# A change to a kernel

A Trainium2 kernel in raw Bass. Each change is traced through the code before it is run; then its result is given, and at the end why.

## The inputs

From the reference program:

~~~python
kernel_name = 'mk_gnn_resnorm_d1_gnn_r8_119b18'
_drawn_inputs = setup_inputs
def setup_inputs(seed: int=0):
    np.random.seed(seed)
    _w = jnp.asarray
    def _rec_inputs():
        import jax
        import jax.numpy as jnp
        _gk = jax.random.key(seed)
        x = -0.0003713 + 1 * jax.random.normal(jax.random.fold_in(_gk, 1), (12500, 128), jnp.float32)
        _s = jax.random.randint(jax.random.fold_in(_gk, 2), (100000,), 0, 12500, jnp.int32)
        _d = jax.random.randint(jax.random.fold_in(_gk, 3), (100000,), 0, 12500, jnp.int32)
        _loop = jnp.arange(12500, dtype=jnp.int32)
        src = jnp.concatenate([_s, _d, _loop])
        dst = jnp.concatenate([_d, _s, _loop])
        _o = jnp.argsort(dst, stable=True)
        src = src[_o]
        dst = dst[_o]
        edge_type_8 = jax.random.randint(jax.random.fold_in(_gk, 12), (212500,), 0, 8, jnp.int32)
        return (x, src, dst, edge_type_8)
    x, src, dst, edge_type_8 = _rec_inputs()
    def _L0_gnn_setup():
        import jax, jax.numpy as jnp
        import numpy as np
        N_NODES = 12500
        N_EDGES = 75000
        HID = 128
        N_ETYPES = 8
        key = jax.random.key(seed)
        ks = jax.random.split(key, 10)
        s = 1.0 / np.sqrt(HID)
        return {'h': jax.random.normal(ks[0], (N_NODES, HID), dtype=jnp.float32), 'edge_index': jax.random.randint(ks[1], (2, N_EDGES), 0, N_NODES, dtype=jnp.int64), 'edge_type': jax.random.randint(ks[2], (N_EDGES,), 0, N_ETYPES, dtype=jnp.int64), 'message_W': jax.random.uniform(ks[3], (N_ETYPES, HID, HID), jnp.float32, -s, s), 'message_b': jax.random.uniform(ks[4], (N_ETYPES, HID), jnp.float32, -s, s), 'gru_w_ih': jax.random.uniform(ks[5], (3 * HID, HID), jnp.float32, -s, s), 'gru_w_hh': jax.random.uniform(ks[6], (3 * HID, HID), jnp.float32, -s, s), 'gru_b_ih': jax.random.uniform(ks[7], (3 * HID,), jnp.float32, -s, s), 'gru_b_hh': jax.random.uniform(ks[8], (3 * HID,), jnp.float32, -s, s)}
    _L0_gnn_all = _L0_gnn_setup()
    _L0_gnn_in = {k: v for k, v in _L0_gnn_all.items() if k in ('message_W', 'message_b', 'gru_w_ih', 'gru_w_hh', 'gru_b_ih', 'gru_b_hh')}
    del _L0_gnn_all
    return {'x': x, 'src': src, 'dst': dst, 'edge_type_8': edge_type_8, 'L0_gnn_message_W': _L0_gnn_in['message_W'], 'L0_gnn_message_b': _L0_gnn_in['message_b'], 'L0_gnn_gru_w_ih': _L0_gnn_in['gru_w_ih'], 'L0_gnn_gru_w_hh': _L0_gnn_in['gru_w_hh'], 'L0_gnn_gru_b_ih': _L0_gnn_in['gru_b_ih'], 'L0_gnn_gru_b_hh': _L0_gnn_in['gru_b_hh']}
def setup_inputs(seed=0):
    import zlib
    import numpy as np
    out = dict(_drawn_inputs(seed))
    spreads = {}
    factors = {'L0_gnn_gru_b_ih': 4.308, 'L0_gnn_gru_b_hh': 5.666}
    for name, (base, spread) in spreads.items():
        noise = np.random.default_rng([zlib.crc32(name.encode()), seed]).standard_normal(out[name].shape)
        drawn = base * np.exp(spread * noise) if base else spread * noise
        out[name] = jnp.asarray(drawn.astype(out[name].dtype))
    for name, factor in factors.items():
        out[name] = (out[name] * factor).astype(out[name].dtype)
    return out
~~~

## The kernel

This version passes the check below. Parts that the changes do not touch are left out, as marked.

~~~python
from contextlib import ExitStack
import concourse.bass as bass
from concourse import mybir
P = 128
F32 = mybir.dt.float32
BF16 = mybir.dt.bfloat16
I32 = mybir.dt.int32
ALU = mybir.AluOpType
ACT = mybir.ActivationFunctionType
AX = mybir.AxisListType.X
EPS = 1e-5
NEWTON = 3
def gnn_kernel(nc, x, src, dst, etype, w_msg, b_msg, w_ih, w_hh, b_ih, b_hh, out):
    ds = bass.ds
    NODES, HID = x.shape
    EDGES = src.shape[0]
    TYPES = w_msg.shape[0]
# ... lines 18 to 20 left out
    SPAN = 16
    CODES = SPAN * TYPES
    WINDOW = 64
    LAG = 2
    EARLY = 10
# ... lines 26 to 71 left out
    APPLIED = 3 * WINDOW
    TURNED = APPLIED + HID
    acc = nc.dram_tensor("message_rows", (ACC_ROWS, HID), F32, kind="Internal").ap()
    ctx = ExitStack()
    with ctx:
# ... lines 77 to 89 left out
        sums_room = sb("sums_room", [P, TYPES * TURNED])
# ... lines 91 to 128 left out
        earlier = sb("earlier", [P, P])
        iota_i = sb("iota_i", [P, CODES], I32)
        iota_f = sb("iota_f", [P, CODES])
# ... lines 132 to 156 left out
        onehot = [sb(f"onehot{c}", [P, n, CODES]) for c, n in enumerate(EARLY_GROUPS)]
        counts = sb("counts", [P, 3, WINDOW])
        messages_T = sb("messages_T", [P, ACC_ROWS])
        loops = sb("loops", [2 * TYPES, P], BF16)
        def sets(name, cols, dt=F32):
            return [sb(f"{name}{s}", [P, cols], dt) for s in range(2)]
        x_next = sb("x_next", [P, HID])
        x_turned = sb("x_turned", [P, P])
        x_T = sb("x_T", [P, P])
        messages = sb("messages", [P, P])
        x_tile = sets("x_tile", HID)
        out_tile = sets("out_tile", HID)
        t_y = sets("t_y", HID)
        rz = sets("rz", 2 * HID)
        t_rh = sets("t_rh", HID)
        t_pre = sets("t_pre", HID)
        t_n = sets("t_n", HID)
        t_d = sets("t_d", HID)
        t_zd = sets("t_zd", HID)
        t_h = sets("t_h", HID)
        stats = sets("stats", nc.vector.BN_STATS_DIM)
        mean_var = sets("mean_var", nc.vector.BN_AGGR_DIM)
        var_eps = sets("var_eps", 1)
        half_bits = sets("half_bits", 1, I32)
        root_a = sets("root_a", 1)
        root_b = sets("root_b", 1)
        rstd = sets("rstd", 1)
        G_COLS = BLOCKS * P
        g_src_T, g_type_T, g_dst_T, g_raw_f = [work[:, n * G_COLS:(n + 1) * G_COLS].bitcast(F32) for n in range(4)]
        g_raw = work[:, 3 * G_COLS:4 * G_COLS].rearrange("p (b e) -> p b e", e=P)
        g_square = [onehot[0][:, k, :] for k in range(EARLY_GROUPS[0])]
        g_idx = sb("g_idx", [P, 1], I32)
        g_col = sb("g_col", [P, 1])
        g_wide = g_square[0]
        g_types = sb("g_types", [P, TYPES])
        g_rows = t_h[1]
        g_rows_T = g_square[1]
        g_same = g_square[2]
        g_before = g_square[3]
        g_n = sb("g_n", [P, 1])
        g_first = sb("g_first", [P, 1])
        g_rise = sb("g_rise", [P, 1])
        g_row = sb("g_row", [P, 1], I32)
        g_msg = g_square[4]
        g_sum = g_square[5]
        g_acc = t_zd[1]
        agg = [pb(f"agg{c}") for c in range(3)]
        cnt = pb("cnt")
        codes = pb("codes")
# ... lines 206 to 212 stand in the diff
        early_dst_in = sem("early_dst_in")
        early_type_in = sem("early_type_in")
        first_in = sem("first_in")
        dst_in = sem("dst_in")
        src_in = sem("src_in")
        type_in = sem("type_in")
        weights_in = sem("weights_in")
        consts = sem("consts")
        zeroed = sem("zeroed")
        prep = sem("prep")
        packing = sem("packing")
        src_f_ready = sem("src_f_ready")
        type_f_ready = sem("type_f_ready")
        src_turned = sem("src_turned")
        src_ready = sem("src_ready")
        rel_ready = sem("rel_ready")
        turned = sem("turned")
        turned_copied = sem("turned_copied")
        bias_steps = sem("bias_steps")
        bias_split = sem("bias_split")
        bias_in = sem("bias_in")
        banks_zero = sem("banks_zero")
        messages_zero = sem("messages_zero")
        offset_ready = sem("offset_ready")
        codes_ready = sem("codes_ready")
        early_ready = sem("early_ready")
        bad_ready = sem("bad_ready")
        bad_summed = sem("bad_summed")
        fits_ready = sem("fits_ready")
        next_ready = sem("next_ready")
        carried = sem("carried")
        words_ready = sem("words_ready")
        rel_words_ready = sem("rel_words_ready")
        fields_ready = sem("fields_ready")
        fields_turned = sem("fields_turned")
        fields_copied = sem("fields_copied")
        tiles_first_ready = sem("tiles_first_ready")
        tiles_first_in = sem("tiles_first_in")
        packed_code_ready = sem("packed_code_ready")
        packed_offset_ready = sem("packed_offset_ready")
        loops_zero = sem("loops_zero")
        spread_ready = sem("spread_ready")
        gathered = [sem(f"gathered{k}") for k in range(EARLY_ROUND)]
        gathered_second = [sem(f"gathered_second{k}") for k in range(EARLY_ROUND)]
        idx_ready = [sem(f"idx_ready{c}") for c in range(3)]
        masks_ready = [sem(f"masks_ready{c}") for c in range(3)]
# ... lines 259 to 264 left out
        counts_copied = sem("counts_copied")
        applied = sem("applied")
        window_added = [sem(f"window_added{c}") for c in range(2)]
        added = sem("added")
# ... lines 269 to 273 left out
        x_in = sem("x_in")
        x_tile_in = sem("x_tile_in")
        last_x_tile_in = sem("last_x_tile_in")
        xt_ready = sem("xt_ready")
        x_turned_ready = sem("x_turned_ready")
        x_T_ready = sem("x_T_ready")
        messages_ready = sem("messages_ready")
# ... lines 281 to 346 left out
        def since(r, first):
            return not isinstance(r, int) or r >= first
# ... lines 349 to 359 left out
        def wait_used(engine, semaphore, count):
            if not (isinstance(count, int) and count == 0):
                engine.wait_ge(semaphore, count)
        @block.sync
        def _(sp):
# ... lines 365 to 408 left out
            def load_x(j, n=P):
                wait_used(sp, xt_ready, j)
# ... lines 411 to 421 left out
            def round_(r):
                load_x(r)
                store_out(r - LAG - 1)
                load_x_tile(r - LAG)
            flag = load_flag(sp)
            with sp.If(flag):
# ... lines 428 to 437 left out
                for r in range(LAG + 1, EARLY - 1):
# ... lines 439 to 448 left out
                store_out(last - LAG - 1)
                load_x_tile(last - LAG)
                store_out(last - LAG)
# ... lines 452 to 485 left out
        def _(pool):
            nc.gpsimd.memset(ident[:], 0.0).then_inc(consts, 1)
            nc.gpsimd.memset(ones[:], 1.0).then_inc(consts, 1)
            nc.gpsimd.iota(iota_i[:], pattern=[[1, CODES]], base=0, channel_multiplier=0).then_inc(consts, 1)
            nc.gpsimd.iota(bound[:], pattern=[[P, EARLY]], base=-P * (LAG - 1), channel_multiplier=0).then_inc(consts, 1)
            nc.gpsimd.iota(row_bound[:], pattern=[[4 * P // ROUND, 3]], base=P * (EARLY - LAG + 1),
# ... lines 492 to 552 left out
        def _(act):
# ... lines 554 to 556 left out
            copy(src_f[:, 0, :], src_e[:, 0, :]).then_inc(src_f_ready, 1)
            act.wait_ge(src_turned, 1)
            copy(src_T[:, 0:EARLY_ROUND], turn[:, 0:EARLY_ROUND]).then_inc(src_ready, 1)
            copy(src_T[:, EARLY_ROUND:P], turn[:, EARLY_ROUND:P]).then_inc(src_ready, 1)
            with nc.allow_non_contiguous_dma(reason="the first dst of every early edge tile, once"):
                act.dma_start(first_early[0:1, :],
                              dst[0:EARLY_EDGES:P].rearrange("(p e) -> p e", p=1)).then_inc(first_in, 16)
            extra = EARLY_TILES - P
            act.wait_ge(early_src_in, 16)
            copy(src_f[0:extra, 1, :], src_e[0:extra, 1, :]).then_inc(src_f_ready, 1)
            act.wait_ge(src_turned, 2)
            copy(src_T[:, P:EARLY_TILES], agg[0][:, 0:extra]).then_inc(src_ready, 1)
            act.wait_ge(early_type_in, 32)
            copy(type_f[:, 0, :], type_e[:, 0, :])
            copy(type_f[0:extra, 1, :], type_e[0:extra, 1, :]).then_inc(type_f_ready, 1)
            act.wait_ge(turned, 1)
            copy(rel_T[:, 0:EARLY_TILES], agg[1][:, 0:EARLY_TILES]).then_inc(turned_copied, 1)
            act.wait_ge(turned, 2)
            copy(kinds_T[:, 0:EARLY_TILES, 0], agg[2][:, 0:EARLY_TILES]).then_inc(turned_copied, 1)
            act.wait_ge(zeroed, 1)
            for a in range(1, len(LOTS) - 1):
                n = (LOTS[a + 1] - LOTS[a]) // P
                copy(messages_T[:, LOTS[a]:LOTS[a + 1]].rearrange("p (n w) -> p n w", w=P),
                     zeros_f[:, 0:P].unsqueeze(1).broadcast_to([P, n, P])).then_inc(messages_zero, 1)
            act.wait_ge(turned, 3)
            copy(w_ih_T[:, :], gates[:, 0:GATE]).then_inc(turned_copied, 1)
            act.wait_ge(turned, 4)
            copy(w_hh_T[:, :], msg[:, 0:GATE]).then_inc(turned_copied, 1)
            def zero_sums(c):
                return copy(agg[c][:, :], zeros_f[:, :])
            def zero_counts():
                return copy(cnt[:, 0:3 * WINDOW], zeros_f[:, 0:3 * WINDOW])
            def next_indices(r, c, n, start):
                copy(idx[:, start:start + n], src_T[:, ds(column(r, start), n)]).then_inc(idx_ready[c], 1)
            def copy_sums(r, c):
                act.wait_ge(tiles_done[c], r + 1)
                wait_used(act, applied, r)
                read = copy(sums[:, :, c * WINDOW:(c + 1) * WINDOW], agg[c][:, :].rearrange("p (n t) -> p t n", t=TYPES))
                if isinstance(r, int) and r == LAST:
                    read.then_inc(sums_copied[c], 1)
                else:
                    read.then_inc(sums_read[c], 1)
                    act.wait_ge(sums_read[c], r + 1)
                    zero_sums(c).then_inc(sums_copied[c], 1)
            def copy_counts(r):
                act.wait_ge(counted, r + 1)
                wait_used(act, applied, r)
# ... lines 604 to 609 stand in the diff
                act.wait_ge(x_turned_ready, j + 1)
# ... lines 611 to 617 stand in the diff
                    act.wait_ge(loop_x_ready[1], j - (EARLY - 1))
                copy(x_turned[:, :], xt).then_inc(x_turned_ready, 1)
            def copy_loops(r):
                act.wait_ge(loops_added, r - (EARLY - 2))
                if since(r, EARLY + 1):
                    act.wait_ge(spread_done[1], r - EARLY)
                copy(loops[:, :], loops_T[:, ds((r - 1) * P, P)]).then_inc(loops_ready, 1)
            def copy_messages(j, nodes_added):
                act.wait_ge(*nodes_added)
                wait_used(act, gates_ready, j)
                copy(messages[:, :], messages_T[:, ds(j * P, P)]).then_inc(messages_ready, 1)
            def finish_rz(j):
                s = of(j)
                act.wait_ge(gates_ready, j + 1)
                if not s:
                    wait_used(act, zd_ready, j)
                nc.scalar.activation(rz[s][:, :], gates[:, 0:2 * HID], ACT.Sigmoid).then_inc(rz_ready, 1)
            def finish_n(j):
                s = of(j)
                act.wait_ge(pre_ready, j + 1)
                if not s:
                    wait_used(act, h_ready, j)
                nc.scalar.activation(t_n[s][:, :], t_pre[s][:, :], ACT.Tanh).then_inc(n_ready, 1)
            def fields_as_floats(r):
                for n, name in ((0, "src"), (2, "type"), (3, "next_kind")):
                    act.wait_ge(packing, AT[name])
                    copy(part(n).bitcast(F32)[:, 0:ROW_SLOTS], part(n)[:, 0:ROW_SLOTS]).then_inc(fields_ready, 1)
            def copy_field(n):
                field, chunk = divmod(n, CHUNKS)
                END = EARLY_TILES + PACKED_TILES
                act.wait_ge(fields_turned, n + 1)
                to = (src_T[:, EARLY_TILES:END], rel_T[:, EARLY_TILES:END],
                      kinds_T[:, EARLY_TILES:END, 0], kinds_T[:, EARLY_TILES:END, 1])[field]
# ... lines 651 to 658 stand in the diff
                for c, _, _ in groups(r):
                    copy_sums(r, c)
                    if since(r, EARLY - 1):
# ... lines 662 to 686 stand in the diff
                finish_n(r - LAG)
                copy_sums(r, 0)
                finish_rz(r - 1)
                finish_n(r - 1)
            flag = load_flag(act)
            with act.If(flag):
                act.wait_ge(turned_copied, N_TURNED)
                for c in range(3):
                    zero_sums(c)
                zero_counts().then_inc(banks_zero, 1)
                each_round(act, round_)
                last_round()
            with act.Else():
                for n, (a, b0, nb) in enumerate(G_TURNS):
                    if b0 == 0:
                        act.wait_ge(g_raw_in, 48 * (a + 1))
                        copy(g_raw_f[:, :], work[:, 3 * G_COLS:4 * G_COLS]).then_inc(g_raw_f_ready, 1)
                    act.wait_ge(g_turned, n + 1)
                    copy((g_src_T, g_type_T, g_dst_T)[a][:, b0 * P:(b0 + nb) * P],
                         agg[n % 3][:, 0:nb * P]).then_inc(g_turned_copied, 1)
                with act.Fori(0, EDGE_TILES) as i:
                    act.wait_ge(g_xt_ready, i + 1)
                    copy(g_rows_T[:, :], agg[0][:, 0:P]).then_inc(g_xt_copied, 1)
                    act.wait_ge(g_sum_ready, i + 1)
                    copy(g_sum[:, :], msg[:, 0:HID]).then_inc(g_sum_copied, 1)
                with act.Fori(0, NODE_TILES) as j:
                    act.wait_ge(g_acc_turned, j + 1)
                    copy(messages_T[:, ds(j * P, P)], agg[0][:, 0:P]).then_inc(g_acc_copied, 1)
                def finish(j):
                    act.wait_ge(xt_ready, j + 1)
                    wait_used(act, gates_ready, j)
                    copy(x_T[:, :], xt).then_inc(x_T_ready, 1)
                    copy_messages(j, (g_acc_copied, NODE_TILES))
                    finish_rz(j)
                    finish_n(j)
                each_node_tile(act, finish)
        @block.vector
        def _(dve):
            steps = [0]
            def step(ins):
                steps[0] += 1
                ins.then_inc(prep, 1)
                dve.wait_ge(prep, steps[0])
            def pack(name, make, width=6 * PIECE, size=PIECE, one_by_one=False):
                base = AT[name] - 6
                for i in range(6):
# ... lines 733 to 825 left out
            nc.vector.tensor_copy(codes[:, 0:CODES], iota_f[:, :]).then_inc(codes_ready, 1)
# ... lines 827 to 831 left out
            step(nc.vector.tensor_reduce(bad_sum[0:1, 0:1], cnt[0:1, 0:N_BAD], AX, ALU.add))
# ... lines 833 to 850 left out
            def small_masks(r):
                wait_used(dve, counted, r)
                for c, n, start in groups(r):
                    cols = ds(column(r, start), n)
                    nc.vector.tensor_tensor(
                        node_mask[c][:, 0:n, :], rel_T[:, cols].unsqueeze(2).broadcast_to([P, n, SPAN]),
                        codes[:, 0:SPAN].unsqueeze(1).broadcast_to([P, n, SPAN]), ALU.is_equal)
                    nc.vector.tensor_tensor(
                        type_mask[c][:, 0:n, 0:2 * TYPES].rearrange("p n (a t) -> p n a t", t=TYPES),
                        kinds_T[:, cols, :].unsqueeze(3).broadcast_to([P, n, 2, TYPES]),
                        codes[:, 0:TYPES].unsqueeze(1).unsqueeze(1).broadcast_to([P, n, 2, TYPES]),
                        ALU.is_equal).then_inc(masks_ready[c], 1)
            def make_onehot(r, c):
                n, start = (EARLY_GROUPS[c], EARLY_START[c]) if early(r) else (GROUPS[c], START[c])
                wait_used(dve, tiles_done[c], r)
                nc.vector.tensor_tensor(
                    onehot[c][:, 0:n, :], code_T[:, ds(column(r, start), n)].unsqueeze(2).broadcast_to([P, n, CODES]),
                    codes[:, 0:CODES].unsqueeze(1).broadcast_to([P, n, CODES]),
                    ALU.is_equal).then_inc(onehot_ready[c], 1)
# ... lines 870 to 875 left out
            def add_messages(r, bank):
                nodes = first_nodes(r)
                dve.wait_ge(applied, r + 1)
                for c, node in enumerate(nodes):
                    ins = nc.vector.tensor_tensor(messages_T[:, ds(node, WINDOW)], messages_T[:, ds(node, WINDOW)],
                                                  bank[:, c * WINDOW:(c + 1) * WINDOW], ALU.add)
                    if c < len(nodes) - 1:
                        ins.then_inc(window_added[c], 1)
                        dve.wait_ge(window_added[c], r + 1)
                ins.then_inc(added, 1)
            def add_loops(r):
                nodes = first_nodes(r)
                dve.wait_ge(counts_copied, r + 1)
# ... lines 889 to 895 left out
            def loop_x(j, h):
                dve.wait_ge(x_turned_ready, j + 1)
                dve.wait_ge(spread_done[h], j - (EARLY - 2))
                dve.wait_ge(applied, j + 1)
                nc.vector.tensor_tensor(
                    sums[:, 4 * h:4 * h + 4, APPLIED:TURNED], turn[:, :].rearrange("p (t n) -> p t n", t=4),
                    x_turned[:, :].unsqueeze(1).broadcast_to([P, 4, P]), ALU.mult).then_inc(loop_x_ready[h], 1)
            def make_messages(j, due):
                dve.wait_ge(added, due)
                dve.wait_ge(applied, due)
                dve.wait_ge(gates_ready, j)
                nc.vector.tensor_tensor(messages[:, :], messages_T[:, ds(j * P, P)], msg[:, APPLIED:TURNED],
                                        ALU.add).then_inc(messages_ready, 1)
# ... lines 909 to 936 left out
            def finish_out(j):
                s = of(j)
                dve.wait_ge(n_ready, j + 1)
                if s:
                    dve.wait_ge(last_x_tile_in, 16)
                else:
                    dve.wait_ge(x_tile_in, (j + 1) * 16)
                nc.vector.tensor_tensor(t_d[s][:, :], x_tile[s][:, :], t_n[s][:, :], ALU.subtract).then_inc(d_ready, 1)
                dve.wait_ge(d_ready, j + 1)
                nc.vector.tensor_tensor(t_zd[s][:, :], t_d[s][:, :], rz[s][:, HID:2 * HID], ALU.mult).then_inc(zd_ready, 1)
                dve.wait_ge(zd_ready, j + 1)
                nc.vector.tensor_tensor(t_h[s][:, :], t_zd[s][:, :], t_n[s][:, :], ALU.add).then_inc(h_ready, 1)
                dve.wait_ge(h_ready, j + 1)
                nc.vector.tensor_tensor(t_y[s][:, :], t_h[s][:, :], x_tile[s][:, :], ALU.add).then_inc(y_ready, 1)
                dve.wait_ge(y_ready, j + 1)
                nc.vector.bn_stats(stats[s][:, :], t_y[s][:, :]).then_inc(stats_ready, 1)
                dve.wait_ge(fits_ready, 1)
                dve.wait_ge(stats_ready, j + 1)
                nc.vector.bn_aggr(mean_var[s][:, :], stats[s][:, :]).then_inc(mv_ready, 1)
                dve.wait_ge(mv_ready, j + 1)
                inverse_root(j)
                dve.wait_ge(root_steps, j * ROOT_STEPS + ROOT_STEPS)
                if not s:
                    wait_used(dve, out_stored, j * 16)
                nc.vector.tensor_scalar(out_tile[s][:, :], t_y[s][:, :], mean_var[s][:, 0:1], rstd[s][:, 0:1],
                                        ALU.subtract, ALU.mult).then_inc(out_ready, 1)
            def finish(j):
                finish_pre(j)
                finish_out(j)
# ... lines 966 to 998 left out
                pack_slots("next_kind", lambda i, a, b: nc.vector.tensor_scalar(
                    part(3)[:, a:b], word_row[:, a:b], SRC_BITS + TYPE_BITS, (1 << NEXT_BITS) - 1,
                    ALU.logical_shift_right, ALU.bitwise_and))
                pack_slots("shifts", lambda i, a, b: nc.vector.tensor_scalar(
                    shift_words[:, a:b], word_row[:, a:b], SHIFT, None, ALU.logical_shift_right))
            def take_nodes():
                pack_slots("rel", lambda i, a, b: nc.vector.tensor_tensor(
                    rel_words[:, a:b].rearrange("r (k e) -> r k e", e=P), shift_words[:, a:b].rearrange("r (k e) -> r k e", e=P),
                    shift_words[:, a:b:P].unsqueeze(2).broadcast_to([ROWS, (b - a) // P, P]), ALU.subtract))
                nc.vector.tensor_scalar(row_tiles_first[0:ROWS, :], shift_words[:, 0:ROW_SLOTS:P], row_first[0:ROWS, 0:1], None,
                                        ALU.add).then_inc(tiles_first_ready, 1)
                step(nc.vector.tensor_scalar(row_void[0:ROWS, :], iota_f[0:ROWS, 0:P], row_over[0:ROWS, 0:1], 1000.0,
                                             ALU.is_ge, ALU.mult))
                dve.wait_ge(packing, AT["rel"])
                over = rel_words[:, ROW_SLOTS - P:ROW_SLOTS]
                nc.vector.tensor_tensor(over, over, row_void[0:ROWS, :], ALU.add).then_inc(rel_words_ready, 1)
            def number_packed():
                dve.wait_ge(fields_copied, FIELDS * CHUNKS)
                for a in range(EARLY_TILES, TILES, 2 * P):
                    cols = slice(a, min(a + 2 * P, TILES))
                    last = nc.vector.scalar_tensor_tensor(out=code_T[:, cols], in0=rel_T[:, cols], scalar=float(TYPES),
                                                          in1=kinds_T[:, cols, 0], op0=ALU.mult, op1=ALU.add)
                last.then_inc(packed_code_ready, 1)
                dve.wait_ge(tiles_first_in, 16)
                first = first_packed[0:1, :].rearrange("p (i k) -> p i k", k=ROUND)
                off = offset_packed[0:1, :].rearrange("p (i k) -> p i k", k=ROUND)
                for a, n in zip(START, GROUPS):
                    last = nc.vector.tensor_tensor(off[:, :, a:a + n], first[:, :, a:a + n],
                                                   first[:, :, a:a + 1].broadcast_to([1, PACKED_COLS // ROUND, n]), ALU.subtract)
                last.then_inc(packed_offset_ready, 1)
                dve.wait_ge(packed_code_ready, 1)
            def prepare(r):
                if r == 1:
                    dve.wait_ge(type_in, ROW_DMAS * 16)
                    take_shifts()
                elif r == 2:
                    make_words()
                elif 3 <= r <= 5:
                    move_words(2 * r - 6)
                    move_words(2 * r - 5)
                elif r == 6:
                    move_words(6)
                    take_src()
                elif r == 7:
                    take_fields()
                    take_nodes()
                elif r == EARLY - 1:
# ... lines 1046 to 1069 stand in the diff
                if not since(r, EARLY):
                    prepare(r)
                small_masks(r + 1)
                make_onehot(r + 1, 0)
            def last_round():
                r = LAST
                finish_pre(r - LAG - 1)
                add_loops(r)
                add_messages(r - 1, msg)
                make_messages(r - LAG, r)
                loop_x(r - 1, 0)
                loop_x(r - 1, 1)
                finish_out(r - LAG - 1)
                finish_pre(r - LAG)
                finish_out(r - LAG)
                add_messages(r, agg[1])
                make_messages(r - 1, r + 1)
                finish_pre(r - 1)
                finish_out(r - 1)
            flag = load_flag(dve)
            with dve.If(flag):
                dve.wait_ge(turned_copied, 2)
                nc.vector.scalar_tensor_tensor(out=code_T[:, 0:EARLY_TILES], in0=rel_T[:, 0:EARLY_TILES], scalar=float(TYPES),
                                               in1=kinds_T[:, 0:EARLY_TILES, 0], op0=ALU.mult, op1=ALU.add).then_inc(early_ready, 1)
                dve.wait_ge(codes_ready, 1)
                small_masks(0)
                dve.wait_ge(early_ready, 1)
                make_onehot(0, 0)
                zero_first_lot()
                dve.wait_ge(messages_zero, N_MESSAGES_ZERO)
                each_round(dve, round_)
                last_round()
            with dve.Else():
                zero_first_lot()
                dve.wait_ge(type_in, ROW_DMAS * 16)
                for a, value in enumerate((0, 0, PAD_ROW)):
                    if a > 0:
                        dve.wait_ge(g_turned_copied, a * (len(G_TURNS) // 3))
                    nc.vector.memset(g_raw[:, BLOCKS - 1, :], value).then_inc(g_pad, 1)
                for k in range(TYPES):
                    dve.wait_ge(gathered_second[k], 16)
                nc.vector.memset(b_wide[:, :], 0.0).then_inc(g_bias_zero, 1)
                split_bias()
                dve.wait_ge(codes_ready, 1)
                dve.wait_ge(g_turned_copied, len(G_TURNS))
                STEPS = 6 + TYPES
                with dve.Fori(0, EDGE_TILES) as i:
# ... lines 1117 to 1137 left out
                    for t in range(1, TYPES):
                        bank = agg[2] if t < 4 else cnt
# ... lines 1140 to 1150 left out
        def _(pe):
# ... lines 1152 to 1165 left out
            nc.tensor.matmul(cnt[:, 0:N_BAD], ones[:, :], bad[:, :], start=True, stop=True).then_inc(bad_summed, 1)
            pe.wait_ge(weights_in, N_WEIGHTS * 16)
            for bank, w in ((gates, w_ih_rows), (msg, w_hh_rows)):
                for a in range(3):
                    last = nc.tensor.transpose(bank[:, a * P:(a + 1) * P], w[:, a, :], ident[:, :])
                last.then_inc(turned, 1)
            pe.wait_ge(turned_copied, N_TURNED)
            pe.wait_ge(zeroed, N_ZEROED)
            pe.wait_ge(offset_ready, 1)
            def offsets(r):
                if isinstance(r, int) and r == EARLY:
                    pe.wait_ge(packed_offset_ready, 1)
                offs = []
                for c, n, start in groups(r):
                    values = offset_early if early(r) else offset_packed
                    a = column(r, start) if early(r) else packed(r, start)
                    _, group = nc.values_load_multi_w_load_instructions(
                        values[0:1, ds(a, n)], engines=[pe.engine], min_val=0, max_val=WINDOW - SPAN,
                        skip_runtime_bounds_check_because="checked on the chip before this path is taken")
                    offs.append(group)
                return offs
            def count_tiles(r, offs):
                if isinstance(r, int) and r == 0:
                    pe.wait_ge(banks_zero, 1)
                else:
                    pe.wait_ge(counts_copied, r)
                for c, n, start in groups(r):
                    pe.wait_ge(masks_ready[c], r + 1)
                    for k in range(n):
                        last = nc.tensor.matmul(cnt[:, ds(offs[c][k] + c * WINDOW, SPAN)], type_mask[c][:, k, :],
                                                node_mask[c][:, k, :], start=False, stop=True, skip_group_check=True)
                last.then_inc(counted, 1)
            def sum_tiles(r, c, offs):
                _, n, start = groups(r)[c]
                if not (isinstance(r, int) and r == 0):
                    pe.wait_ge(sums_copied[c], r)
                pe.wait_ge(onehot_ready[c], r + 1)
                second = isinstance(r, int) and r == 1
                for k in range(n):
                    if second:
                        pe.wait_ge(gathered_second[start + k], 16)
                    elif not since(r, 1):
                        pe.wait_ge(gathered[start + k], 16)
                    else:
                        pe.wait_ge(gathered[start + k], r * 16)
                    last = nc.tensor.matmul(agg[c][:, ds(offs[c][k] * TYPES, CODES)],
                                            (rows_second if second else rows)[:, start + k, :],
                                            onehot[c][:, k, :], start=False, stop=True, skip_group_check=True)
                last.then_inc(tiles_done[c], 1)
# ... lines 1215 to 1221 stand in the diff
                loops_too = since(r, EARLY)
                pe.wait_ge(sums_copied[2], r + 1)
                pe.wait_ge(counts_copied, r + 1)
                wait_used(pe, added, r)
                if loops_too:
                    wait_loops(r)
                cols = TURNED if loops_too else APPLIED
                for t in range(TYPES):
                    nc.tensor.matmul(msg[:, 0:cols], w_type[:, t, :], sums[:, t, 0:cols], start=t == 0, stop=False,
                                     skip_group_check=True)
                nc.tensor.matmul(msg[:, 0:APPLIED], b_type[:, :], counts[:, :, :].rearrange("p c n -> p (c n)"),
# ... lines 1233 to 1242 stand in the diff
                if h == 1:
                    pe.wait_ge(loop_x_ready[0], r - (EARLY - 1))
                elif isinstance(r, int) and r == EARLY:
                    pe.wait_ge(spread_ready, 1)
                    pe.wait_ge(fields_copied, FIELDS * CHUNKS)
                else:
                    pe.wait_ge(loop_x_ready[1], r - EARLY)
                for t in range(4):
                    last = nc.tensor.matmul(turn[:, t * P:(t + 1) * P], spread[:, 4 * h + t, :], loops[:, :], start=True, stop=True)
                last.then_inc(spread_done[h], 1)
            def gates_from_x(j):
                wait_used(pe, pre_ready, j)
                if isinstance(j, int) and j == 0:
                    pe.wait_ge(bias_in, PARTS * 16)
                pe.wait_ge(x_T_ready, j + 1)
                nc.tensor.matmul(gates[:, :], rows012[:, :], bias_parts[:, :], start=True, stop=False)
                nc.tensor.matmul(gates[:, 0:2 * HID], x_T[:, :], w_hh_T[:, 0:2 * HID], start=False, stop=False)
                nc.tensor.matmul(gates[:, 3 * HID:4 * HID], x_T[:, :], w_hh_T[:, 2 * HID:GATE], start=False, stop=False)
            def gates_from_messages(j):
                pe.wait_ge(messages_ready, j + 1)
                nc.tensor.matmul(gates[:, 0:GATE], messages[:, :], w_ih_T[:, :], start=False, stop=True).then_inc(gates_ready, 1)
            def make_gates(j):
                gates_from_x(j)
                gates_from_messages(j)
            def turn_field(n):
                field, chunk = divmod(n, CHUNKS)
                if field == 1:
                    pe.wait_ge(rel_words_ready, 1)
                else:
                    pe.wait_ge(fields_ready, (1, 0, 2, 3)[field])
                wait_used(pe, fields_copied, n)
                words = (src_words, rel_words, type_words, next_words)[field]
                for k in range(4):
                    a = (4 * chunk + k) * P
                    last = nc.tensor.transpose(turn[:, k * ROWS:(k + 1) * ROWS], words[:, a:a + P], ident[0:ROWS, 0:ROWS])
                last.then_inc(fields_turned, 1)
            def round_(r):
# ... lines 1280 to 1292 stand in the diff
                    make_gates(r - LAG)
            def last_round():
# ... lines 1295 to 1302 stand in the diff
                wait_loops(r)
                for t in range(TYPES):
                    nc.tensor.matmul(msg[:, APPLIED:TURNED], w_type[:, t, :], sums[:, t, APPLIED:TURNED],
                                     start=t == 0, stop=t == TYPES - 1)
                sum_tiles(r, 0, offs)
                gates_from_x(r - 1)
                pe.wait_ge(counts_copied, r + 1)
                pe.wait_ge(sums_copied[0], r + 1)
                pe.wait_ge(sums_copied[1], r)
                nc.tensor.matmul(agg[1][:, 0:WINDOW], b_type[:, :], counts[:, 0, :], start=True, stop=False)
                for t in range(TYPES):
                    last = nc.tensor.matmul(agg[1][:, 0:WINDOW], w_type[:, t, :], sums[:, t, 0:WINDOW],
                                            start=False, stop=t == TYPES - 1)
                last.then_inc(applied, 1)
                gates_from_messages(r - 1)
            flag = load_flag(pe)
            with pe.If(flag):
                each_round(pe, round_)
                last_round()
            with pe.Else():
                for n, (a, b0, nb) in enumerate(G_TURNS):
                    if b0 == 0:
                        pe.wait_ge(g_raw_f_ready, a + 1)
                    if n >= 3:
                        pe.wait_ge(g_turned_copied, n - 2)
                    for b in range(nb):
                        last = nc.tensor.transpose(agg[n % 3][:, b * P:(b + 1) * P],
                                                   g_raw_f[:, (b0 + b) * P:(b0 + b + 1) * P], ident[:, :])
                    last.then_inc(g_turned, 1)
                pe.wait_ge(g_turned_copied, len(G_TURNS))
                pe.wait_ge(g_bias_in, 16)
                with pe.Fori(0, EDGE_TILES) as i:
                    pe.wait_ge(g_wide_ready, i + 1)
                    nc.tensor.transpose(agg[1][:, 0:P], g_wide[:, :], ident[:, :])
                    pe.wait_ge(g_gathered, (i + 1) * 16)
                    nc.tensor.transpose(agg[0][:, 0:P], g_rows[:, :], ident[:, :]).then_inc(g_xt_ready, 1)
                    pe.wait_ge(g_xt_copied, i + 1)
                    for h, bank in enumerate((agg[2], cnt)):
                        cols = slice(h * 4 * HID, (h + 1) * 4 * HID)
                        nc.tensor.matmul(bank[:, :], row0[:, :], b_wide[:, cols], start=True, stop=False)
                        last = nc.tensor.matmul(bank[:, :], g_rows_T[:, :],
                                                w_type[:, 4 * h:4 * h + 4, :].rearrange("p t d -> p (t d)"),
                                                start=False, stop=True)
                    last.then_inc(g_prod_ready, 1)
                    pe.wait_ge(g_msg_ready, i + 1)
                    nc.tensor.matmul(msg[:, 0:HID], g_same[:, :], g_msg[:, :], start=True, stop=True).then_inc(g_sum_ready, 1)
                def turn_acc(j):
# ... lines 1350 to 1354 left out
                def finish(j):
                    pe.wait_ge(x_in, (j + 1) * 16)
                    wait_used(pe, x_T_ready, j)
                    nc.tensor.transpose(xt, x_next[:, :], ident[:, :]).then_inc(xt_ready, 1)
# ... lines 1359 to 1377 left out
~~~

## The check

Each version is built for the chip and then run in the instruction-level simulator with its race detector on. The run must end, and the outputs must be finite and agree with the reference within bounds. A version can fail by a data race, a semaphore race, a deadlock, NaN or inf, wrong values, a read of memory that it has not written, or a refusal by the build. The simulator fills memory that was never written with NaN and refuses most reads of bytes that still belong to an earlier tile. The race detector takes semaphore waits and drains, with what follows from them, as order. Queue order serves between TensorE's matmuls and transposes, except in the row-tile case below; on another engine it does not order a compute instruction's write after an earlier compute instruction's read, whatever the distance. It also counts as data races, when nothing orders them, two engines on one PSUM bank and 32-partition quadrant, reads included; two matmuls from different row tiles of one tiling mode into one bank and quadrant; and two Pool instructions in which different Q7 cores both read or both write the same 16 partitions, the cores being counted from each operand's start partition. A wait on an engine's compute instruction covers its earlier compute instructions. Most reads of SBUF or PSUM bytes last written under another tensor's name are refused, padding included.

## Change 1, to the kernel above

~~~diff
--- before.py
+++ after.py
@@ -206,7 +206,7 @@
         msg = pb("msg")
         gates = pb("gates")
         turn = pb("turn")
-        xt = msg[:, TURNED:TURNED + P]
+        xt = cnt[:, 3 * P:4 * P]
         filled = sem("filled")
         src0_in = sem("src0_in")
         early_src_in = sem("early_src_in")
@@ -604,6 +604,8 @@
                 if since(r, EARLY):
                     act.wait_ge(loops_added, r - (EARLY - 1))
                 copy(counts[:, :, :], cnt[:, 0:3 * WINDOW].rearrange("p (c n) -> p c n", c=3)).then_inc(counts_read, 1)
+                if since(r, 1):
+                    copy_turned(r - 1)
                 act.wait_ge(counts_read, r + 1)
                 zero_counts().then_inc(counts_copied, 1)
             def copy_x_T(j):
@@ -611,7 +613,6 @@
                 wait_used(act, gates_ready, j)
                 copy(x_T[:, :], x_turned[:, :]).then_inc(x_T_ready, 1)
             def copy_turned(j):
-                act.wait_ge(xt_ready, j + 1)
                 if since(j, 1):
                     act.wait_ge(x_T_ready, j)
                 if since(j, EARLY):
@@ -651,8 +652,12 @@
                 copy(to.rearrange("p (r k) -> p k r", k=ROW_TILES)[:, 4 * chunk:4 * chunk + 4, :],
                      turn[:, 0:4 * ROWS].rearrange("p (k r) -> p k r", k=4)).then_inc(fields_copied, 1)
             def round_(r):
+                if since(r, LAG + 1):
+                    finish_rz(r - LAG - 1)
                 if since(r, LAG):
                     copy_x_T(r - LAG)
+                if since(r, LAG + 1):
+                    finish_n(r - LAG - 1)
                 copy_counts(r)
                 if isinstance(r, int) and r == EARLY - 2:
                     fields_as_floats(r)
@@ -662,25 +667,16 @@
                         next_indices(r + 1, c, GROUPS[c], START[c])
                     for n in FIELD_STEPS.get((r, c), ()) if isinstance(r, int) else ():
                         copy_field(n)
-                    if c == 0:
-                        if since(r, LAG + 1):
-                            finish_rz(r - LAG - 1)
-                        if since(r, 1):
-                            copy_turned(r - 1)
-                        if since(r, EARLY):
-                            copy_loops(r)
-                    if c == 1:
-                        if since(r, LAG + 1):
-                            finish_n(r - LAG - 1)
-                        if since(r, LAG) and not since(r, EARLY + 1):
-                            copy_messages(r - LAG, (added, r))
+                    if c == 0 and since(r, EARLY):
+                        copy_loops(r)
+                    if c == 1 and since(r, LAG) and not since(r, EARLY + 1):
+                        copy_messages(r - LAG, (added, r))
             def last_round():
                 r = LAST
                 copy_x_T(r - LAG)
                 finish_rz(r - LAG - 1)
                 copy_counts(r)
                 finish_n(r - LAG - 1)
-                copy_turned(r - 1)
                 copy_loops(r)
                 copy_x_T(r - 1)
                 finish_rz(r - LAG)
@@ -1046,24 +1042,22 @@
                     number_packed()
             def round_(r):
                 make_onehot(r, 1)
+                make_onehot(r, 2)
                 if since(r, LAG + 1):
                     finish_pre(r - LAG - 1)
-                make_onehot(r, 2)
+                    finish_out(r - LAG - 1)
+                if since(r, 1):
+                    add_messages(r - 1, msg)
                 if isinstance(r, int) and r == EARLY - 1:
                     dve.wait_ge(fields_turned, FIELDS * CHUNKS)
                     nc.vector.memset(loops_T[:, :], 0.0).then_inc(loops_zero, 1)
                     dve.wait_ge(loops_zero, 1)
                 if since(r, EARLY - 1):
                     add_loops(r)
-                if since(r, 1):
-                    add_messages(r - 1, msg)
                 if since(r, EARLY + 1):
                     make_messages(r - LAG, r)
                 if since(r, EARLY):
                     loop_x(r - 1, 0)
-                if since(r, LAG + 1):
-                    finish_out(r - LAG - 1)
-                if since(r, EARLY):
                     loop_x(r - 1, 1)
                 if isinstance(r, int) and r == 1:
                     split_bias()
@@ -1215,7 +1209,6 @@
             def wait_loops(r):
                 for h in range(2):
                     pe.wait_ge(loop_x_ready[h], r - (EARLY - 1))
-                pe.wait_ge(x_turned_ready, r)
                 if since(r, EARLY + 1):
                     pe.wait_ge(messages_ready, r - 1)
             def apply_weights(r):
@@ -1233,10 +1226,7 @@
                                  start=False, stop=True, skip_group_check=True).then_inc(applied, 1)
             def turn_x(j):
                 pe.wait_ge(x_in, (j + 1) * 16)
-                wait_used(pe, x_turned_ready, j)
-                pe.wait_ge(added, j + 1)
-                if since(j, EARLY):
-                    pe.wait_ge(messages_ready, j)
+                pe.wait_ge(counts_copied, j + 1)
                 nc.tensor.transpose(xt, x_next[:, :], ident[:, :]).then_inc(xt_ready, 1)
             def spread_loops(r, h):
                 pe.wait_ge(loops_ready, r - (EARLY - 1))
@@ -1280,13 +1270,13 @@
                 offs = offsets(r)
                 if since(r, 1):
                     apply_weights(r - 1)
+                if since(r, 1):
+                    turn_x(r - 1)
                 count_tiles(r, offs)
                 for c in range(3):
                     sum_tiles(r, c, offs)
                     for n in FIELD_STEPS.get((r, c), ()) if isinstance(r, int) else ():
                         turn_field(n)
-                    if c == 0 and since(r, 1):
-                        turn_x(r - 1)
                     if c < 2 and since(r, EARLY):
                         spread_loops(r, c)
                 if since(r, LAG):
@@ -1295,8 +1285,8 @@
                 r = LAST
                 offs = offsets(r)
                 apply_weights(r - 1)
+                turn_x(r - 1)
                 count_tiles(r, offs)
-                turn_x(r - 1)
                 spread_loops(r, 0)
                 spread_loops(r, 1)
                 make_gates(r - LAG)
~~~

### Trace

1. The hunks, in order:
- `xt` moves from `msg[:, TURNED:TURNED + P]` to `cnt[:, 3 * P:4 * P]`, columns 384 to 511 of the `cnt` bank.
- `copy_counts(r)` gains `copy_turned(r - 1)` between the counts copy and its zeroing.
- `copy_turned` loses its `xt_ready` wait.
- ACT `round_`: `finish_rz` and `finish_n` move ahead of `copy_counts`; `last_round` loses its separate `copy_turned`.
- DVE `round_`: `make_onehot(r, 2)`, `finish_out` and `add_messages` move earlier.
- `wait_loops` loses `x_turned_ready`.
- `turn_x` swaps its `x_turned_ready`, `added` and `messages_ready` waits for `counts_copied >= j + 1`.
- PE `round_` and `last_round`: `turn_x` moves ahead of `count_tiles`.

2. Bank fit. `cnt` is written at `cnt[:, 0:3 * WINDOW]`, columns 0 to 191, by counts and zeroing. In the other path it is written as `bank[:, :]` against four types of 128 columns, so it has 512 fp32 columns. Columns 384 to 511 end exactly at the 2 KiB bank. No bytes overlap the counts.

3. Does the transpose spoil the count accumulation? `turn_x` puts a start-type write into the same bank and quadrants. The Trainium skill's PSUM page says that such a write clears the written bits of the whole bank over those quadrants, not the data, and that a later matmul without the flag overwrites where a bit is clear and adds where it is set. In round r the order on PE is transpose, then all of `count_tiles(r)`, so the clear never falls between two count matmuls. The data underneath was set to zero by `zero_counts`. The first count matmul on a column overwrites a zero and sets the bit; later ones add. A column that no tile reaches keeps its written zero. With the bits left set instead, the result is the same, as the seed is 0. The counts stay right.

4. Who orders PE against ACT on `cnt`? At r = 1, `turn_x(0)` waits `counts_copied >= 1`, which comes from `zero_counts` in `copy_counts(0)`. At r = 12, `turn_x(11)` waits 12, from `copy_counts(11)`. At LAST, `turn_x(LAST - 1)` waits LAST. On ACT the zeroing follows `copy_turned`, so that wait covers both ACT reads and the ACT write. The other way, ACT waits `counted >= r + 1`, attached to the last count matmul, which comes after the transpose on PE. The skill's tensor page says that matmuls complete in program order. That replaces the dropped `xt_ready` wait, and the bank is never shared at one time.

5. Within ACT: the zeroing writes columns 0 to 191 after `act.wait_ge(counts_read, r + 1)`, so the counts read is finished. The `x_turned` copy reads other columns. No unordered write after read arises there.

6. `x_turned` as a single buffer. `copy_turned(j)` waits `x_T_ready >= j`. In round r, j = r - 1, and `copy_x_T(r - 2)`, issued earlier in the same round, makes the count r - 1. From j = 10 on it also waits `loop_x_ready[1] >= j - 9`; at r = 11 that is 1, produced by `loop_x(9, 1)` in DVE round 10. `loop_x` half 0 precedes half 1 on DVE and is covered. Reads are covered too: `copy_x_T(r - 2)` waits `x_turned_ready >= r - 1`, met in round r - 1, and `loop_x(r - 1, h)` waits `x_turned_ready >= r`.

7. The removed waits of `turn_x` and `wait_loops` kept `msg` reads apart from `xt` writes. `msg` is now written by `apply_weights` in these rounds. Its DVE readers are `add_messages` and `make_messages`. The next `apply_weights(r)` keeps `wait_used(pe, added, r)`, and `wait_loops` keeps `messages_ready >= r - 1` from r = 11. At r = 11, `make_messages(9, 11)` raises the count from 9 to 10, and the wait asks 10. This also closes the last round's direct matmuls into `msg`, which call `wait_loops(r)` first. `x_next` is still protected on the load side by `wait_used(sp, xt_ready, j)`.

8. Can the new ACT order lock up? Round 12: `finish_rz(9)` needs `gates_ready >= 10`, from `make_gates(9)` at the end of PE round 11. `copy_x_T(10)` needs `x_turned_ready >= 11`, from ACT round 11. `finish_n(9)` needs `pre_ready >= 10`, from `finish_pre(9)` in DVE round 12, behind two `make_onehot` calls that need only `tiles_done >= 12`, from PE round 11. `copy_counts(12)` then needs `counted >= 13`; PE gets there through `apply_weights(11)` and `turn_x(11)`, which ask `sums_copied[2] >= 12`, `added >= 11`, `loop_x_ready >= 2` and `counts_copied >= 12`, all from round 11. No loop.

9. The new DVE order, round 12: `finish_out(9)` needs `n_ready >= 10`, which ACT gives before `copy_counts`. `add_messages(11)` needs `applied >= 12`. `add_loops(12)` needs `counts_copied >= 13`. `loop_x(11, 0)` needs `spread_done[0] >= 3`; PE issues `spread_loops(12, 0)` after `copy_loops(12)`, which needs `loops_added >= 4` from that same `add_loops`, already passed. `spread_loops(12, 1)` needs `loop_x_ready[0] >= 3`, then `loop_x(11, 1)` follows. `make_gates(10)` needs `messages_ready >= 11`, made before the `loop_x` calls. The chain is acyclic.

10. Early rounds. At r = 9 DVE waits for `fields_turned`. The field steps themselves are left out, but `add_messages(8)` now precedes this wait, so ACT's `copy_messages(7, (added, 9))` is released earlier than before. `finish_out(6)` depends only on ACT round 9's opening lines. The wait has fewer blockers behind it, not more.

11. Single buffers moved in time: `rz` is guarded by `zd_ready`, `t_n` by `h_ready`, and `t_pre` by the `n_ready` wait in the preceding `finish_out`. For `messages_T`, `add_messages(r - 1)` waits `applied >= r`, and `apply_weights(r - 1)` waited `added >= r - 1`, so consecutive window additions are ordered.

12. Last round: `copy_counts(LAST)` holds the final `copy_turned(LAST - 1)`, and `copy_x_T(LAST - 1)` comes afterwards. DVE's `add_loops(LAST)` and both `loop_x` calls find their counts. The sync queue's `load_x(r)` asks `xt_ready >= r`, raised earlier on PE than before.

13. The fallback path places `xt` in `cnt` too. Its edge loop reads `cnt` on DVE, and PE's `g_msg_ready` wait plausibly stands after those reads, but the deciding DVE lines are left out. PE reuses `cnt` each trip under that same wait, so the transposes after the loop add no weaker case.

14. Weighing: the riskiest new access is the transpose into the bank that accumulates counts. `pe.wait_ge(counts_copied, j + 1)` and its place before `count_tiles` close both the bank conflict and the cleared bits. No fault was met on the printed lines, so the forecast is a pass.

Verdict before the run: it passes the check (chance of passing: 88 in 100).

### Result

The version passed the check. It also gave the right result on a Trainium2 chip.

## Why change 1 passed

A near version failed with a data race:

~~~text
PsumBankConflict: PSUM bank conflict (core 0): PE WRITE(codes) and the earlier DVE READ(codes) both use PSUM bank 4, partitions 0-31, and nothing orders them: the earlier instruction is DVE instruction #115 and engine PE is only synchronized with DVE instructions through #112.
Prior Instruction I-1811 : DVE TensorTensor wait:S[tiles_done2]>=1 out=[dt.float32@onehot2_set:[[640, 128], [1, 640]]] in=[dt.float32@code_T_set+29:[[1594, 128], [1, 5], [0, 128]], dt.float32@codes_set:[[512, 128], [0, 5], [1, 128]]] op=AluOpType.is_equal  update:S[onehot_ready2]++1
[cut]
~~~

From that version to this one:

~~~diff
--- before.py
+++ after.py
@@ -207,5 +207,5 @@
         gates = pb("gates")
         turn = pb("turn")
-        xt = codes[:, CODES:CODES + P]
+        xt = cnt[:, 3 * P:4 * P]
         filled = sem("filled")
         src0_in = sem("src0_in")
@@ -605,4 +605,6 @@
                     act.wait_ge(loops_added, r - (EARLY - 1))
                 copy(counts[:, :, :], cnt[:, 0:3 * WINDOW].rearrange("p (c n) -> p c n", c=3)).then_inc(counts_read, 1)
+                if since(r, 1):
+                    copy_turned(r - 1)
                 act.wait_ge(counts_read, r + 1)
                 zero_counts().then_inc(counts_copied, 1)
@@ -612,5 +614,4 @@
                 copy(x_T[:, :], x_turned[:, :]).then_inc(x_T_ready, 1)
             def copy_turned(j):
-                act.wait_ge(xt_ready, j + 1)
                 if since(j, 1):
                     act.wait_ge(x_T_ready, j)
@@ -659,6 +660,4 @@
                     finish_n(r - LAG - 1)
                 copy_counts(r)
-                if since(r, 1):
-                    copy_turned(r - 1)
                 if isinstance(r, int) and r == EARLY - 2:
                     fields_as_floats(r)
@@ -679,5 +678,4 @@
                 copy_counts(r)
                 finish_n(r - LAG - 1)
-                copy_turned(r - 1)
                 copy_loops(r)
                 copy_x_T(r - 1)
@@ -1229,5 +1227,5 @@
             def turn_x(j):
                 pe.wait_ge(x_in, (j + 1) * 16)
-                wait_used(pe, x_turned_ready, j)
+                pe.wait_ge(counts_copied, j + 1)
                 nc.tensor.transpose(xt, x_next[:, :], ident[:, :]).then_inc(xt_ready, 1)
             def spread_loops(r, h):
@@ -1273,7 +1271,7 @@
                 if since(r, 1):
                     apply_weights(r - 1)
-                count_tiles(r, offs)
                 if since(r, 1):
                     turn_x(r - 1)
+                count_tiles(r, offs)
                 for c in range(3):
                     sum_tiles(r, c, offs)
@@ -1288,6 +1286,6 @@
                 offs = offsets(r)
                 apply_weights(r - 1)
+                turn_x(r - 1)
                 count_tiles(r, offs)
-                turn_x(r - 1)
                 spread_loops(r, 0)
                 spread_loops(r, 1)
~~~

The place most exposed is the transpose into the bank that accumulates counts. `turn_x` waits `pe.wait_ge(counts_copied, j + 1)`. That increment comes from `zero_counts`, which now follows `copy_turned` inside `copy_counts`, so the wait covers ACT's counts read, its `xt` read and its zeroing. In the other direction, ACT waits `counted >= r + 1`. PE issues the transpose before `count_tiles`, so this wait also covers the transpose, which is why dropping `xt_ready` is safe.

The transpose's clearing of written bits is harmless because it falls before the counts, over zeros, as the PSUM page of the Trainium skill describes.

The near version put `xt` in `codes[:, CODES:CODES + P]`. DVE's `make_onehot` reads `codes[:, 0:CODES]` in every `round_`, and `turn_x` waited only for `x_in` and `x_turned_ready`. The message names PE's write of `codes` against a DVE read with `wait:S[tiles_done2]>=1`, PE being ordered only through #112 and not #115. That read is likely `make_onehot(1, 2)`; the PE instruction is cut, and is likely `turn_x`'s transpose. Different columns do not help: the check's rule is one bank and quadrant. In `cnt`, the parties to order in these rounds are PE and ACT, and the printed waits already join them.

The trace in hindsight. The forecast was right. Step 4 decided it, with step 3 for the written bits; both stand when recounted.

Step 10 is false in "`finish_out(6)` depends only on ACT round 9's opening lines": it also waits for an x-tile load (`x_tile_in >= 112` when `s` is 0, else `last_x_tile_in >= 16`), for `fits_ready`, and, when `s` is 0, for `out_stored >= 96`. The conclusion survives. Step 7's first sentence is wrong for `wait_loops`: the wait dropped there kept ACT's read of `xt`, then in `msg`, apart from PE's next matmuls into `msg`, not from a write of `xt`. With `xt` out of `msg` that wait has nothing left to guard, so this conclusion survives too.

Step 13 rested on left-out DVE lines and said "plausibly"; step 11 leaned on the left-out `finish_pre`, and step 10 on unseen field steps. The pass settles the lock-up doubts of steps 8 to 10 for the path that ran. Step 13's doubt stays open.

To carry over. When a scratch region moves into another PSUM bank, list every engine that touches any column of that bank in the same quadrants and find what orders each against the other engines' new accesses, the read as well as the write, in both directions. If the bank accumulates, also place the clearing write so that it never falls between two accumulating matmuls.
